# A change to a kernel

A Trainium2 kernel in Tile. Each change is traced through the code before it is run; then its result is given, and at the end why.

## The inputs

From the reference program:

~~~python
kernel_name = 'mk_perceiver_d2_seqx_r4_8e91da'
~~~

The reference program's inputs, by name, type and shape:

~~~text
x: float32 [32, 64, 256]
ctx_1024: float32 [32, 1601, 256]
mask_BxS2_ik0: int32 [32, 1601]
L0_xattn_wq: float32 [256, 256]
L0_xattn_bq: float32 [256]
L0_xattn_wk: float32 [256, 256]
L0_xattn_bk: float32 [256]
L0_xattn_wv: float32 [256, 256]
L0_xattn_bv: float32 [256]
L0_xattn_wo: float32 [256, 256]
L0_xattn_bo: float32 [256]
L0_attn_basis_q: float32 [32, 256]
L0_attn_phase_q: float32 [256, 32]
L0_attn_amp_q: float32 [256, 32]
L0_attn_basis_k: float32 [32, 256]
L0_attn_phase_k: float32 [256, 32]
L0_attn_amp_k: float32 [256, 32]
L0_attn_basis_v: float32 [32, 256]
L0_attn_phase_v: float32 [256, 32]
L0_attn_amp_v: float32 [256, 32]
L0_attn_basis_o: float32 [32, 256]
L0_attn_phase_o: float32 [256, 32]
L0_attn_amp_o: float32 [256, 32]
L0_ffn_Wg: float32 [256, 1]
L0_ffn_Wq: float32 [256, 256]
L0_ffn_Wk: float32 [256, 256]
L0_ffn_Wv: float32 [256, 256]
L0_ffn_Wo: float32 [256, 256]
L1_xattn_q_w: float32 [256, 256]
L1_xattn_q_b: float32 [256]
L1_xattn_k_w: float32 [256, 256]
L1_xattn_k_b: float32 [256]
L1_xattn_v_w: float32 [256, 256]
L1_xattn_v_b: float32 [256]
L1_attn_ln_gamma: float32 [256]
L1_attn_ln_beta: float32 [256]
L1_attn_w_qkv: float32 [256, 3072]
L1_attn_w_out: float32 [1024, 256]
L1_attn_log_temp: float32 [1]
L1_ffn_Wq: float32 [256, 512]
L1_ffn_bq: float32 [512]
L1_ffn_bn_gamma: float32 [64]
L1_ffn_bn_beta: float32 [64]
L1_ffn_sub_key0: float32 [32, 32]
L1_ffn_sub_key1: float32 [32, 32]
L1_ffn_expert_down: float32 [256, 256]
L1_ffn_expert_up: float32 [256, 256]
~~~

## The kernel

This version passes the check below. Parts that the changes do not touch are left out, as marked.

~~~python
# ... lines 1 to 4 stand in the diff
from concourse import bass_isa, mybir
from concourse._compat import with_exitstack
from concourse.masks import make_identity
F32 = mybir.dt.float32
F32R = mybir.dt.float32r
BF16 = mybir.dt.bfloat16
I32 = mybir.dt.int32
AF = mybir.ActivationFunctionType
# ... lines 13 to 15 left out
DRAM = bass.MemoryType.DRAM
P = 128
NB, NQ, D = 32, 64, 256
NT = NB * NQ // P
NTOK = NB * NQ
NG = NB // 4
NK = 1601
NCH = (NK + P - 1) // P
NKP = NCH * P
NKE = 1608
# ... lines 26 to 35 stand in the diff
NEG = -1.0e30
def drain(steps):
    while True:
        try:
# ... lines 40 to 42 left out
class Kernel:
    def __init__(self, ctx, tc, ins, out):
        self.tc, self.nc, self.ins, self.out = tc, tc.nc, ins, out
        self.flip = 0
        nc = self.nc
        self.const = ctx.enter_context(tc.tile_pool(name="const", bufs=1))
# ... lines 49 to 51 left out
        self.identb = self.const.tile([P, P], BF16, tag="identb", name="identb")
        nc.vector.tensor_copy(self.identb, self.ident)
        self.mhalf = self.const.tile([P, 16], F32, tag="mhalf", name="mhalf")
        nc.gpsimd.memset(self.mhalf, -0.5)
        self.sc = ctx.enter_context(tc.tile_pool(name="sa1_sc", bufs=1))
        keep = ctx.enter_context(tc.tile_pool(name="keep", bufs=1, space=DRAM))
# ... lines 58 to 61 left out
    def evac(self, dst, src):
        self.flip ^= 1
        if self.flip:
            self.nc.scalar.copy(dst, src)
# ... lines 66 to 71 left out
        with self.nc.allow_non_contiguous_dma(reason="a bias, once"):
# ... lines 73 to 82 left out
    def load_weight_T(self, pool, ps, name):
        raw = pool.tile([P, 2, D], F32, tag="wraw", name=f"raw_{name}", bufs=2)
# ... lines 85 to 87 left out
            tp = ps.tile([P, 512], F32, tag="mm", name=f"tp_{name}_{ic}")
# ... lines 89 to 94 left out
    def inv_sqrt(self, pool, var, eps, name):
        nc = self.nc
        shape = list(var.shape)
# ... lines 98 to 116 left out
    def layernorm_T(self, pool, ps, dst, name):
        nc = self.nc
        mv, rstd = self.norm_stats(pool, self.X, name)
        for g in range(4):
            xn = pool.tile([P, 4, D], F32, tag="ln_xn", name=f"{name}_xn{g}", bufs=2)
            for i in range(4):
                t = 4 * g + i
                nc.vector.tensor_scalar(
                    xn[:, i, :], self.X[:, t, :], mv[:, t, 0:1], rstd[:, t : t + 1],
                    ALU.subtract, ALU.mult,
                )
            for cc in range(2):
                tp = ps.tile([P, 512], F32, tag="mm", name=f"{name}_tp{g}_{cc}")
# ... lines 130 to 134 left out
    def project(self, ps, w, xT, col, n, name):
        t = ps.tile([P, 512], F32, tag="mm", name=name)
        for cc in range(2):
            self.nc.tensor.matmul(
                t[:, :n], w[:, cc, col : col + P], xT[:, cc, :], start=(cc == 0), stop=(cc == 1)
            )
        return t
    def power(self, pool, v, name):
        nc = self.nc
        shape = list(v.shape)
        y = pool.tile(shape, F32, tag="rq_y", name=f"{name}_y")
        t = pool.tile(shape, F32, tag="rq_t", name=f"{name}_t")
        nc.gpsimd.tensor_tensor(y, v, self.mhalf[:, : shape[1]], ALU.pow)
        nc.gpsimd.tensor_tensor(t, y, y, ALU.mult)
        nc.gpsimd.tensor_tensor(t, t, v, ALU.mult)
        nc.gpsimd.tensor_scalar(t, t, -0.5, 1.5, ALU.mult, ALU.add)
        nc.gpsimd.tensor_tensor(y, y, t, ALU.mult)
        return y
    def rsqrt(self, pool, var, eps, name):
# ... lines 154 to 165 stand in the diff
        shape = list(ph.shape)
        c1 = 6.28125
        c2 = float.fromhex("0x1.fb5p-10")
        c3 = 2.0 * math.pi - c1 - c2
        n = pool.tile(shape, F32, tag=tags[0], name=f"{name}_n")
        r = pool.tile(shape, F32, tag=tags[1], name=f"{name}_r")
        nc.vector.tensor_scalar(n, ph, 1.0 / (2.0 * math.pi), MAGIC, ALU.mult, ALU.add)
        nc.vector.tensor_scalar(n, n, MAGIC, None, ALU.subtract)
# ... lines 174 to 179 left out
    WNAMES = (
# ... lines 181 to 183 left out
    def load_x(self, t, n):
        xin = self.ins["x"].rearrange("b q d -> (b q) d").rearrange("(t p) d -> p t d", p=P)
        self.nc.sync.dma_start(self.X[:, t : t + n, :], xin[:, t : t + n, :])
    def biases(self, wp, n, which):
        b = self.WNAMES[n][3]
        got = []
        for x in which:
# ... lines 191 to 196 stand in the diff
    def stream_setup(self, wp, bg, bank):
# ... lines 198 to 211 stand in the diff
            self.load_natural(ph[:, :, sl], ins[f"L0_attn_phase_{x}"])
            self.load_natural(am[:, :, sl], ins[f"L0_attn_amp_{x}"])
            nc.sync.dma_start(bas[sl], ins[f"L0_attn_basis_{x}"])
            yield
        self.wff = [self.load_weight(wp, f"L0_ffn_W{x}") for x in "qkvo"]
        self.wg = self.load_cols(wp, ins["L0_ffn_Wg"].rearrange("n o -> (n o)"), 2, "wg")
        self.own = wp.tile([P, 4], F32, tag="own", name="own")
# ... lines 219 to 223 left out
        self.blk = wp.tile([P, P], F32, tag="blk", name="blk")
        nc.gpsimd.memset(self.blk, 0.0)
        for h in (slice(0, 64), slice(64, P)):
            nc.gpsimd.memset(self.blk[h, h], 1.0)
        self.blkb = wp.tile([P, P], BF16, tag="blkb", name="blkb")
        nc.vector.tensor_copy(self.blkb, self.blk)
        yield
        self.eye = wp.tile([P, NQ], BF16, tag="eye", name="eye")
        nc.vector.tensor_tensor(self.eye, self.ident[:, :64], self.ident[:, 64:], ALU.add)
        tri = bg.tile([P, P], F32, tag="oT", name="tri")
# ... lines 234 to 238 left out
        self.tri = wp.tile([P, NQ], BF16, tag="tri", name="tri64")
        for h in (slice(0, 64), slice(64, P)):
# ... lines 241 to 250 left out
        tp = bank("set_wt")
# ... lines 252 to 255 left out
        tp = bank("set_wo")
# ... lines 257 to 263 left out
        tp = bank("set_bt")
# ... lines 265 to 313 left out
            t = bg.tile([P, D], F32, tag="sp", name=f"sa1_{x}_t")
# ... lines 315 to 331 left out
    def weight_max(self, bg, which, got):
        nc = self.nc
        for i, (src, _) in enumerate(self.weight_pieces(which)):
            shape = [P] + list(src.shape)[1:]
            w = bg.tile(shape, F32, tag="sp", name=f"{which}_a{i}")
# ... lines 337 to 344 left out
    def weight_grid(self, which, got, bank):
        part = self.part_max(self.sc, got, f"{which}_am")
# ... lines 347 to 352 left out
    def weight_round(self, bg, which):
        nc = self.nc
        for i, (src, dst) in enumerate(self.weight_pieces(which)):
            shape = [P] + list(src.shape)[1:]
            w = bg.tile(shape, F32, tag="sp", name=f"{which}_b{i}")
# ... lines 358 to 369 left out
    def twice_normed(self, small, bg, t):
        nc = self.nc
        h = bg.tile([P, D], F32, tag="sp", name=f"sa1_h{t}")
        for i, src in enumerate((self.X[:, t, :], h)):
# ... lines 374 to 376 left out
            nc.vector.bn_stats(st[:, 0, :], src)
# ... lines 378 to 381 left out
            nc.vector.tensor_scalar(h, src, mv[:, 0, 0:1], rstd, ALU.subtract, ALU.mult)
# ... lines 383 to 394 left out
    def stream(self):
        nc, tc, ins = self.nc, self.tc, self.ins
        with ExitStack() as ctx:
            def pool(tag, bufs=1, **kw):
                return ctx.enter_context(tc.tile_pool(name=f"st_{tag}", bufs=bufs, **kw))
            wp = pool("wp")
            dram = pool("dram", space=DRAM)
            inp = pool("in", 2)
            kq = pool("kq")
            kp_ = pool("kst")
            vp_ = pool("v")
            pt = pool("pt", 3)
# ... lines 407 to 413 stand in the diff
            ps_a = pool("psa", 1, space=PSUM)
            ctx.enter_context(tc.manual_schedule())
            self.rows = dram.tile([NB, NKP], BF16, tag="rows", name="rows")
            self.wscale = {}
            acc = ps_a.tile([P, 8, NQ], F32, tag="acc", name="acc")
# ... lines 419 to 426 stand in the diff
                return ps_m.tile([P, 512], F32, tag="mm", name=name)
            def normed(g, name):
                x = self.X[:, 2 * g : 2 * g + 2, :]
                st = small.tile([P, 2, 6], F32, tag="st", name=f"{name}_st{g}")
# ... lines 431 to 438 left out
                for t in range(2):
                    nc.vector.tensor_scalar(
                        xn[:, t, :], x[:, t, :], mv[:, t, 0:1], rstd[:, t : t + 1],
                        ALU.subtract, ALU.mult,
                    )
                yield
                tp = bank(f"{name}_xt{g}")
# ... lines 446 to 451 left out
                xT = bg.tile([P, 2, 2 * P], F32, tag="xT", name=f"{name}_xT{g}")
                nc.scalar.copy(xT, tp.rearrange("p (c n) -> p c n", c=2))
                yield
                return xT
            def project(dst, w, xT, name):
                t = bank(name).rearrange("p (c n) -> p c n", c=2)
                for oc in range(2):
                    for cc in range(2):
                        nc.tensor.matmul(
                            t[:, oc, :], w[:, cc, oc * P : (oc + 1) * P], xT[:, cc, :],
# ... lines 462 to 465 left out
            def queries(n, g):
                name = f"xa{n}"
                if g == 0 and n == 1:
                    self.load_natural(self.wq, ins[self.WNAMES[n][0]])
                xT = yield from normed(g, name)
                qp = project(None, self.wq, xT, f"{name}_qp{g}")
# ... lines 472 to 480 left out
                nc.gpsimd.tensor_tensor(qf, qf, qs[:, 0], ALU.subtract)
                yield
                nc.vector.tensor_copy(qs[:, 1], qf)
                nc.gpsimd.tensor_tensor(qs[:, 2], qf, qs[:, 1], ALU.subtract)
# ... lines 485 to 487 left out
                qd = dq.tile([3, D, 2 * P], BF16, tag="qd", name=f"{name}_qd{g}")
                nc.sync.dma_start(qd.rearrange("s (c p) n -> p s c n", p=P), qs)
                waiting[0] = True
# ... lines 491 to 508 stand in the diff
                        tp[:, 4 * q4 : 4 * q4 + 4, :].rearrange("p h d -> p (h d)"),
                        raw[:, 2 * q4 : 2 * q4 + 2, :].rearrange("p b q -> p (b q)"), self.ident,
# ... lines 511 to 533 stand in the diff
            def finish(n, t):
                name = f"xa{n}_{t}"
                raw = bg.tile([P, 8, NQ], F32, tag="fraw", name=f"{name}_raw")
                nc.scalar.copy(raw, acc)
                yield
                yield
                o = yield from heads_out(raw, name, raw[:, :4])
                nc.vector.tensor_tensor(o, o, self.bv[n], ALU.add)
# ... lines 542 to 546 left out
                oT = yield from flipped(o, name, raw[:, 4:])
                ao = bank(f"{name}_ao")
                for c in range(2):
                    nc.tensor.matmul(
                        ao[:, :D], oT[:, c, :], self.wo[:, c, :], start=(c == 0), stop=(c == 1)
                    )
                nc.vector.tensor_tensor(o, ao[:, :D], self.bo, ALU.add)
                nc.vector.tensor_tensor(x, x, o, ALU.add)
                yield
            def attention(g, name, qT, kT, mask, out):
# ... lines 557 to 569 left out
                for t in range(2):
# ... lines 571 to 573 left out
                    for s in range(2):
                        sp = bank(f"{name}_s{g}_{t}_{s}").rearrange(
# ... lines 576 to 593 left out
                        sp = sp.rearrange("p c h k -> p (c h) k")
                        mx = small.tile([P, 8], F32, tag="mx8", name=f"{name}_mx{g}_{t}_{s}")
                        nc.vector.tensor_reduce(mx, sp, AX.X, ALU.max)
                        nc.vector.tensor_tensor(
                            e[:, s], sp, mx.unsqueeze(2).to_broadcast([P, 8, NQ]), ALU.subtract
# ... lines 599 to 603 left out
                    for s in range(2):
                        tp = bank(f"{name}_tp{g}_{t}_{s}").rearrange("p (a n) -> p a n", n=P)
# ... lines 606 to 611 left out
                        nc.scalar.copy(pT[:, 4 * s : 4 * s + 4, :], tp)
                        yield
                    av = bank(f"{name}_av{g}_{t}").rearrange("p (s q) -> p s q", q=NQ)
                    for b in range(2):
                        for q4 in range(4):
                            for hh in range(4):
                                j = hh % 2
                                r = slice(64 * j, 64 * j + 64)
                                pp = 4 * (q4 % 2 ^ b) + 2 * (q4 // 2) + hh // 2
                                nc.tensor.matmul(
                                    av[32 * hh : 32 * hh + 32, 2 * q4 + b, :],
                                    self.v2[r, 2 * t + b, (4 * q4 + hh) // 2, :],
                                    pT[r, pp, 64 * b : 64 * b + 64], start=True, stop=True,
                                )
# ... lines 626 to 633 stand in the diff
                nc_ = len(w)
                for b in range(4):
                    for j in range(2):
                        for cc in range(nc_):
                            nc.tensor.matmul(
                                vp[64 * j : 64 * j + 64, b, :],
                                xT[cc][:, b * NQ : (b + 1) * NQ],
# ... lines 641 to 643 left out
                nc.scalar.copy(
                    self.v2[:, :, :, :16], vp.rearrange("p b (a d) -> p b a d", d=16)
                )
            def self0(g):
                xT = yield from normed(g, "sa0")
                rp = bank(f"sa0_rp{g}")
                for cc in range(2):
                    nc.tensor.matmul(
                        rp[: 3 * NH, : 2 * P], self.basT[:, cc, : 3 * NH], xT[:, cc, :],
                        start=(cc == 0), stop=(cc == 1),
                    )
                rT = bg.tile([3 * NH, 2 * P], F32, tag="oT", name=f"sa0_rT{g}")
                nc.scalar.copy(rT, rp[: 3 * NH, : 2 * P])
                yield
                qp = bank(f"sa0_qp{g}").rearrange("p (c n) -> p c n", c=2)
                for c in range(2):
                    nc.tensor.matmul(
                        qp[:, c, :], self.wT[:NH, c * P : (c + 1) * P], rT[:NH],
# ... lines 662 to 677 left out
                def out(t, oT):
                    rp = bank(f"sa0_ro{g}_{t}")
# ... lines 680 to 693 left out
            def ffn0(g):
                xT = yield from normed(g, "ff0")
# ... lines 696 to 702 left out
                def two(tag):
# ... lines 704 to 788 left out
            def load(i, raw=None):
                if raw is None:
                    raw = inp.tile([P, 2, KG], F32, tag="raw", name=f"raw{i}", bufs=3)
# ... lines 792 to 799 left out
            def split(i):
                raw, n = raws.pop(i), 2 * width(i)
                hi = inp.tile([P, 2, KG], F32R, tag="chi", name=f"chi{i}", bufs=3)
                lo = inp.tile([P, 2, KG], F32R, tag="clo", name=f"clo{i}", bufs=3)
# ... lines 804 to 808 left out
            kds, vs, ksts, cuts, loads, due = {}, {}, {}, [], [], []
# ... lines 810 to 819 left out
            def tick(b=-1):
                if b < 0:
                    due[:], rest = loads[:], due[:]
                    del loads[:]
                    for one in rest:
                        one()
                left = 2
                for one in list(cuts):
                    work = one[1] == "work"
                    if one[0] > b and work:
                        if left == 0:
                            continue
                        left -= 1
                    while True:
                        one[1] = next(one[2], None)
                        if one[1] is None:
                            cuts.remove(one)
                        if one[1] is None or one[0] > b:
# ... lines 838 to 840 left out
            def parted(i, x, quick):
# ... lines 842 to 846 left out
                nc.scalar.copy(ks[:, 0, :, :m], x)
                eng.tensor_tensor(x, x, ks[:, 0, :, :m], ALU.subtract)
                eng.tensor_tensor(ks[:, 2, :, :m], x, upper(x), ALU.subtract)
                if not quick:
                    yield "wait"
                    yield "work"
                nc.scalar.copy(ks[:, 1, :, :m], upper(x))
# ... lines 854 to 860 stand in the diff
                p, tag, k = (inp, "raw", 3) if n else (bg, ("kz", "kT")[x - 1], 1)
                raw = p.tile([P, 2, D], F32, tag=tag, name=f"wraw{n}_{x}", bufs=k)
# ... lines 863 to 869 stand in the diff
                parts = {0: split(0)}
                wk, wv = cut(wraw.pop(), 0, 1), None
                turn = len(seq) // 2
                def keys(i):
                    m = 2 * width(i)
# ... lines 875 to 882 stand in the diff
                    for oc in range(2):
                        j = 0
                        for w, x in ((0, hi), (1, hi), (0, lo)):
                            for cc in range(2):
# ... lines 887 to 891 left out
                    for oc in range(2):
                        nc.vector.tensor_scalar(
                            r[:, oc, :m], kp[:, oc, :m], self.bk[n][:, oc : oc + 1], None,
# ... lines 895 to 897 left out
                    cuts.append([seq[i][0][0], next(steps), steps, i])
                    return 12 * m
                def values(i):
                    hi, lo = parts.pop(i)
# ... lines 902 to 905 left out
                    for j, (b, c) in enumerate(seq[i]):
                        vs[b, c] = v[:, j]
                    vp = bank(f"vp{i}").rearrange("p (i d) -> p i d", i=2)
                    for i1 in range(2):
                        o = slice(i1 * w_, (i1 + 1) * w_)
                        j = 0
                        for cc in range(2):
                            for x, w in ((hi, 0), (hi, 1), (lo, 0)):
# ... lines 914 to 918 left out
                    nc.scalar.copy(
# ... lines 920 to 922 left out
                def fetched(i):
                    if i < len(seq) and i not in raws and i not in parts:
                        raws[i] = None
                        loads.append(lambda: loaded(i))
                def loaded(i):
                    through(NEVER, i - 1 if i == turn + 2 else i - 3)
                    raws[i] = load(i)
                def through(b, i):
                    for one in [x for x in cuts if x[0] == b and x[3] <= i]:
                        for _ in one[2]:
                            pass
                        cuts.remove(one)
                def second(x):
# ... lines 936 to 941 stand in the diff
                parts[1] = split(1)
                two = []
                for i in range(len(seq)):
                    through(NEVER, i)
                    for b in range(2 * NB):
                        through(b, i - 3)
                    yield keys(i)
                    if i + 2 < len(seq):
                        cuts.append([NEVER, "work", halved(i + 2), i + 2])
                    if i == 0:
                        wv = cut(wraw.pop(), 0, 2)
                    if i == turn - 2:
                        loads.append(lambda: second(1))
                    elif i == turn - 1:
                        wk = cut(two[0], 1, 1)
                        loads.append(lambda: second(2))
                        fetched(i + 3)
                    elif i == turn:
                        wv = cut(two[1], 1, 2)
                        fetched(i + 3)
                        fetched(i + 4)
                    elif i < 2 or i > 5:
# ... lines 964 to 966 left out
            def fetch(u):
                b, q4 = divmod(u, 4)
                while keyed.get(b, 0) < NCH:
                    made[0] += next(proj)
# ... lines 971 to 993 stand in the diff
                ksts[u] = k
            def tokens(u):
                b, q4 = divmod(u, 4)
                return qsts[b // 4], 4 * q4, slice((b % 4) * NQ, (b % 4 + 1) * NQ)
            def maxima(u):
                q, h0, tok = tokens(u)
                k = ksts[u]
                mx = small.tile([P, 2, 4], F32, tag="mx", name=f"mx{u}")
                for g, (k0, n) in enumerate(NATGROUPS):
                    sp = [bank(f"sp{u}_{a}_{g}") for a in range(2)]
                    for a in range(2):
                        r = slice(64 * a, 64 * a + 64)
# ... lines 1006 to 1012 stand in the diff
                            mx[:, a, g : g + 1], sp[a][:, :n], AX.X, ALU.max
                        )
                    if g < 3:
                        yield
                neg = small.tile([P, 2], F32, tag="neg", name=f"neg{u}")
                nc.vector.tensor_reduce(neg, mx, AX.X, ALU.max, negate=True)
                mm = small.tile([P, 2, 2], BF16, tag="mm", name=f"mm{u}")
# ... lines 1020 to 1035 stand in the diff
                k = ksts[u]
                two = min(2, NCH - 2 * i)
                m = min(P, NK - 2 * i * P)
                sp = ps_t.tile([P, 2, 4, NQ], F32, tag="tp", name=f"tp{u}_{i}")
                for c in range(two):
# ... lines 1041 to 1047 stand in the diff
                nc.scalar.activation(e[:m, :two], sp[:m, :two], AF.Exp)
                return e
            def weighted(u, i, e):
                b, q4 = divmod(u, 4)
                slot = 2 * q4 + b % 2
                for c in range(2 * i, min(2 * i + 2, NCH)):
                    m = min(P, NK - c * P)
                    for h in range(4):
                        nc.tensor.matmul(
                            acc[32 * h : 32 * h + 17, slot, :], vs[b, c][:m, 4 * q4 + h, :],
                            e[:m, c - 2 * i, h, :], start=(c == 0), stop=(c == NCH - 1),
                        )
            NU = 2 * NB * 4
            proj = projections()
            made = [0]
            def keys_values(target, slack=0.0):
                while made[0] < target * PER_BATCH and (
                    banks[0] < 2 or made[0] < (target - slack) * PER_BATCH
                ):
                    got = next(proj, None)
                    if got is None:
                        return
                    made[0] += got
            ends, spare, groups, current = [], [], [], []
            def prepare():
                for which, n in (("L1_attn_w_qkv", 24), ("L1_attn_w_out", 8)):
                    got = self.sc.tile([P, n], F32, tag=f"wm{n}", name=f"{which}_m")
                    yield from self.weight_max(bg, which, got)
                    yield from self.weight_grid(which, got, bank)
                    yield from self.weight_round(bg, which)
                yield from self.temperature()
            def end_step():
                for queue in (ends, spare):
                    while queue:
                        n, t, steps = queue[0]
                        if next(steps, True) is None:
                            return
                        queue.pop(0)
                        if n == 1:
                            spare.append((2, t, self.twice_normed(small, bg, t)))
                        elif n == 0 and t % 2 == 1:
                            g = t // 2
                            groups.append((128 + 16 * g - 2, self0(g)))
                            groups.append((128 + 16 * g - 1, ffn0(g)))
            def group_step():
                while current or groups:
                    if not current:
                        groups.sort(key=lambda x: x[0])
                        current.append(groups.pop(0)[1])
                    if next(current[0], True) is None:
                        return
                    current.pop()
            raws = {0: load(0)}
            wraw = [weight(0, 1)]
            self.bk = self.biases(wp, 0, "k")
            raws[1] = load(1)
            wraw.insert(0, weight(0, 2))
            self.load_x(0, 2)
# ... lines 1106 to 1132 stand in the diff
                    made[0] += next(proj)
                    tick()
            banks_made(1)
            for _ in range(2):
# ... lines 1137 to 1141 left out
            assert waiting[0]
# ... lines 1143 to 1149 left out
            for i, _ in enumerate(maxima(0)):
                if i < 4:
                    banks_made(1)
            groups.append((15, self.stream_setup(wp, bg, bank)))
            late = []
            for u in range(NU):
# ... lines 1156 to 1161 stand in the diff
                    groups.append((u + 15, queries(*divmod((u + 15) // 16, NG))))
                if u + 2 < NU and u + 2 not in ksts:
                    fetch(u + 2)
                nat = maxima(u + 1) if u + 1 < NU else iter(())
                for i, js in enumerate(((0, 1, 2), (3, 4), (5, 6))):
                    for _ in range((2, 2, 0)[i]):
                        next(nat, None)
                    for done in late:
                        weighted(*done)
                        if done[1] == 6 and done[0] % 8 == 7:
                            n, t = divmod(done[0] // 8, NT)
                            ends.append((n, t, finish(n, t)))
                            next(ends[-1][2])
# ... lines 1175 to 1195 left out
    def part_max(self, pool, cols, name):
        part = pool.tile([P, 1], F32, tag="am_part", name=f"{name}_part")
        self.nc.vector.tensor_reduce(part, cols, AX.X, ALU.max)
        return part
    def spread_max(self, pool, part, name, bank):
        got = pool.tile([P, 1], F32, tag=name, name=name)
        tp = bank(f"{name}_all")[:, :P]
        self.nc.tensor.matmul(tp, part.to_broadcast([P, P]), self.ident, start=True, stop=True)
# ... lines 1204 to 1234 left out
    def exact_exp(self, pool, x, name):
# ... lines 1236 to 1240 left out
        hi = 0.693359375
# ... lines 1242 to 1255 left out
    def l1_self(self, one, qk):
        nc, tc, sc = self.nc, self.tc, self.sc
        temp = self.temp
        with ExitStack() as ctx:
            keep = ctx.enter_context(tc.tile_pool(name="sa1_keep", bufs=1))
            small = ctx.enter_context(tc.tile_pool(name="sa1_small", bufs=2))
# ... lines 1262 to 1274 left out
            def two(name, tags=(0, 1, 2, 3)):
# ... lines 1276 to 1416 left out
            rows = rz.rearrange("p t j a -> p t (j a)")
# ... lines 1418 to 1592 left out
    NE, NKEY, PAD = 256, 32, 36
    SENT, HIT = -1.0e30, 1.0e30
    PRODUCTS = {1: 4, 7: 5, 10: 6, 11: 7}
    def pk_setup(self, one, psum):
        nc, ins, NKEY = self.nc, self.ins, self.NKEY
        def tile(name, shape):
            return one.tile(shape, F32, tag=name, name=f"pk_{name}")
# ... lines 1600 to 1607 left out
        raw = tile("raw", [P, 2, D])
# ... lines 1609 to 1642 left out
        tp = psum("pk_kt")
# ... lines 1644 to 1646 left out
        tp = psum("pk_dt")
# ... lines 1648 to 1662 left out
    def pk_front(self, ctx, qk, add, two):
        nc, tc = self.nc, self.tc
        small = ctx.enter_context(tc.tile_pool(name="pk_fs", bufs=2))
        work = ctx.enter_context(tc.tile_pool(name="pk_fw", bufs=2))
# ... lines 1667 to 1680 left out
        def normed(t, n, got=None):
# ... lines 1682 to 1693 left out
            for i in range(n):
                nc.scalar.activation(
                    xn[:, i, :], self.X[:, t + i, :], AF.Identity,
                    bias=off[:, i : i + 1], scale=rstd[:, i : i + 1],
                )
            return xn
        def flipped(t, n, xn):
            tp = banks(f"pk_xt{t}")
            for cc in range(2):
                for i in range(n):
                    nc.tensor.transpose(
                        tp[:, cc, i * P : (i + 1) * P], xn[:, i, cc * P : (cc + 1) * P],
                        self.ident,
                    )
            nc.scalar.copy(hT[:, :, t * P : (t + n) * P], tp[:, :, : n * P])
# ... lines 1709 to 1738 left out
        for g in range(4):
# ... lines 1740 to 1749 left out
            if g == 0:
                add(12, 4)
                got = stats(12, 4)
# ... lines 1753 to 1756 left out
        def one(name):
            return small.tile([P, 1], F32, tag=name, name=f"pk_{name}")
# ... lines 1759 to 1783 left out
    def l1_ffn(self, hT, qT, G):
        nc, tc = self.nc, self.tc
        NE, NKEY, PAD, SENT, HIT = self.NE, self.NKEY, self.PAD, self.SENT, self.HIT
        with ExitStack() as ctx:
            big = ctx.enter_context(tc.tile_pool(name="pk_big", bufs=1))
            small = ctx.enter_context(tc.tile_pool(name="pk_small", bufs=2))
            work = ctx.enter_context(tc.tile_pool(name="pk_w", bufs=2))
# ... lines 1791 to 1796 left out
            def bank(name, tag):
                return psum.tile([P, 512], F32, tag=tag, name=name, bufs=1 + (tag in "bce"))
# ... lines 1799 to 1830 left out
            def scores(t):
                sp = bank(f"pk_sp{t}", "b")
# ... lines 1833 to 1837 left out
                raw = work.tile([P, 16, NKEY], F32, tag="sraw", name=f"pk_sraw{t}")
# ... lines 1839 to 1932 left out
            raws, nps, ws, prs, wps, aTs, ops = {}, {}, {}, {}, {}, {}, {}
# ... lines 1934 to 1996 left out
    def run(self):
        self.stream()
        with self.tc.tile_pool(name="pk_one", bufs=1) as one, self.tc.manual_schedule():
# ... lines 2000 to 2004 left out
def kernel(**inputs):
# ... lines 2006 to 2009 left out
    arrays, ins = {}, {}
    for name, value in inputs.items():
# ... lines 2012 to 2014 left out
        elif name in ("L1_xattn_q_w", "L1_xattn_k_w", "L1_xattn_v_w"):
# ... lines 2016 to 2018 left out
        ins[name] = nc.dram_tensor(
# ... lines 2020 to 2026 left out
~~~

## The check

Each version is built for the chip and then run in the instruction-level simulator with its race detector on. The run must end, and the outputs must be finite and agree with the reference within bounds. A version can fail by a data race, a semaphore race, a deadlock, NaN or inf, wrong values, a read of memory that it has not written, or a refusal by the build. The simulator fills memory that was never written with NaN and refuses most reads of bytes that still belong to an earlier tile. Tile gives a tile its slot at its first write; tiles of one tag take their slots in the order in which the code first writes them, while other ready work may be reordered; a deadlock over slots is found when the kernel is built.

## Change 1, to the kernel above

~~~diff
--- before.py
+++ after.py
@@ -1,4 +1,5 @@
 import math
+from itertools import product
 from contextlib import ExitStack
 import concourse.bass as bass
 import concourse.tile as tile
@@ -26,10 +27,8 @@
 KG = 2 * P
 MLAST = NKE - (NCH - 1) * P
 NATGROUPS = [(0, 401), (401, 400), (801, 400), (1201, 400)]
-ROWS = [slice(r + a, r + b, c) for r in (0, 64) for a, b, c in ((0, 32, 2), (1, 32, 2), (35, 51, 1))]
-MAXR, MASKR = slice(96, 98), slice(34, 99, 64)
-PARTS = ((0, 0), (0, 2), (1, 1), (0, 0), (2, 0), (1, 1))
-QPARTS = ((0, 2), (1, 0), (0, 1), (2, 0), (0, 1), (1, 0))
+FIRST, SECOND, THIRD = slice(0, 32, 2), slice(1, 32, 2), slice(33, 64, 2)
+MAXR, MASKR, ZERO = 32, 36, 40
 NH = 32
 INNER = 1024
 MAGIC = 12582912.0
@@ -154,12 +153,25 @@
         v = pool.tile(list(var.shape), F32, tag="rq_v", name=f"{name}_v")
         self.nc.gpsimd.tensor_scalar(v, var, eps, None, ALU.add)
         return self.power(pool, v, name)
-    def split_fp32r(self, pool, src, name, tag):
+    def split_fp32r(self, pool, src, name, tag, keys):
         nc = self.nc
-        hi = pool.tile(list(src.shape), F32R, tag=f"{tag}_hi", name=f"{name}_hi")
-        lo = pool.tile(list(src.shape), F32R, tag=f"{tag}_lo", name=f"{name}_lo")
-        nc.vector.tensor_copy(hi, src)
-        nc.vector.tensor_tensor(lo, src, hi.bitcast(F32), ALU.subtract)
+        hi = pool.tile([P, 2, D], F32R, tag=f"{tag}_hi", name=f"{name}_hi")
+        lo = pool.tile([P, 2, D], F32R, tag=f"{tag}_lo", name=f"{name}_lo")
+        views = [(src, hi, lo)]
+        if keys:
+            views = [
+                (
+                    src.rearrange("p c (q j a d) -> p a (c q) d j", j=2, a=2, d=16)[:, a],
+                    *(
+                        x.rearrange("p c (q d a j) -> p a (c q) d j", a=2, j=2, d=16)[:, a]
+                        for x in (hi, lo)
+                    ),
+                )
+                for a in range(2)
+            ]
+        for src, h, l in views:
+            nc.vector.tensor_copy(h, src)
+            nc.vector.tensor_tensor(l, src, h.bitcast(F32), ALU.subtract)
         return hi, lo
     def cosine(self, pool, dst, ph, name, tags):
         nc = self.nc
@@ -191,6 +203,17 @@
             full = self.ins[b % x if n else b + x]
             if x == "v":
                 got.append(self.load_row(wp, full, D, f"b{x}{n}"))
+            elif x == "k":
+                t = wp.tile([P, 2], F32, tag=f"bk{n}", name=f"bk{n}")
+                with self.nc.allow_non_contiguous_dma(reason="a bias, once"):
+                    for q, a, j in product(range(2), repeat=3):
+                        (self.nc.sync if n else self.nc.scalar).dma_start(
+                            t[64 * q + 2 * a + j : 64 * q + 64 : 4],
+                            full.rearrange("(c q j a d) -> q j a d c", q=2, j=2, a=2, d=16)[
+                                q, j, a
+                            ],
+                        )
+                got.append(t)
             else:
                 got.append(self.load_cols(wp, full, 2, f"b{x}{n}"))
         return got
@@ -198,14 +221,14 @@
         nc, ins = self.nc, self.ins
         self.wo = self.load_weight(wp, "L0_xattn_wo")
         self.bo = self.load_row(wp, ins["L0_xattn_bo"], D, "bo0")
-        for n, x in ((0, "v"), (1, "q"), (1, "k"), (1, "v")):
+        for n, x in ((0, "v"), (1, "q"), (1, "k")):
             dict(q=self.bq, k=self.bk, v=self.bv)[x].extend(self.biases(wp, n, x))
         yield
         self.wT = wp.tile([P, D], F32, tag="wT", name="wT")
         self.woT = wp.tile([NH, D], F32, tag="woT", name="woT")
         self.basT = wp.tile([P, 2, P], F32, tag="basT", name="basT")
         ph = bg.tile([P, 2, 4 * NH], F32, tag="kz", name="ph")
-        am = bg.tile([P, 2, 4 * NH], F32, tag="o", name="am")
+        am = bg.tile([P, 2, 4 * NH], F32, tag="xT", name="am")
         bas = bg.tile([P, D], F32, tag="kT", name="bas")
         for i, x in enumerate("qkvo"):
             sl = slice(i * NH, (i + 1) * NH)
@@ -407,7 +430,7 @@
             small = pool("s", 4)
             work = pool("w", 2)
             bg = pool("bg", 1)
-            dkv = pool("dk", 4, space=DRAM)
+            dkv = pool("dk", space=DRAM)
             dq = pool("dq", 2, space=DRAM)
             ps_t = pool("pst", 2, space=PSUM)
             ps_m = pool("psm", 5, space=PSUM)
@@ -419,8 +442,10 @@
             nc.vector.memset(acc, 0.0)
             def layer(b):
                 return b // NB
-            def parity(x):
-                return x.rearrange("p (j a) n -> a p j n", a=2)
+            def parity(x, a):
+                return x.rearrange("p (j a) n -> a p j n", a=2)[a]
+            def halves(x):
+                return x.rearrange("(r p) h n -> r p h n", r=2)
             banks = [0]
             def bank(name):
                 banks[0] += 1
@@ -491,18 +516,22 @@
                 yield
                 yield
                 q = qring[g % 2]
-                for x, (r, two) in enumerate(zip(ROWS, QPARTS)):
-                    for a, part in enumerate(two):
+                qh = halves(q)
+                for a in range(2):
+                    for r, rows, part in (
+                        (a, FIRST, 0), (1 - a, FIRST, 2), (a, SECOND, 1), (1 - a, SECOND, 0),
+                        (a, THIRD, 0), (1 - a, THIRD, 1),
+                    ):
                         nc.sync.dma_start(
-                            parity(q[r])[a],
+                            parity(qh[r, rows], a),
                             qd[part].rearrange("(j a d) n -> a d j n", a=2, d=16)[a],
                         )
-                    if x % 2:
-                        yield
-                nc.sync.dma_start(q[MAXR], q[51:53])
+                        if r != a:
+                            yield
+                nc.sync.dma_start(q[MAXR : P : 64], q[ZERO : P : 64])
                 qsts[NG * n + g] = q
                 yield
-            def heads_out(raw, name, o=None):
+            def heads_out(raw, name, o):
                 tp = bank(f"{name}_ot").rearrange("p (h d) -> p h d", d=32)
                 for q4 in range(4):
                     nc.tensor.transpose(
@@ -511,23 +540,17 @@
                     )
                 rs = small.tile([P, 16], F32, tag="rs", name=f"{name}_rc")
                 nc.vector.reciprocal(rs, tp[:, :, 16])
-                if o is None:
-                    o = bg.tile([P, 16, 16], F32, tag="o", name=f"{name}_o")
-                else:
-                    o = o.rearrange("p a (h d) -> p (a h) d", d=16)
+                o = o.rearrange("p a (h d) -> p (a h) d", d=16)
                 nc.vector.tensor_tensor(
                     o, tp[:, :, :16], rs.unsqueeze(2).to_broadcast([P, 16, 16]), ALU.mult
                 )
                 yield
                 return o.rearrange("p h d -> p (h d)")
-            def flipped(o, name, oT=None):
+            def flipped(o, name, oT):
                 tp = bank(f"{name}_oT").rearrange("p (c n) -> p c n", n=P)
                 for c in range(2):
                     nc.tensor.transpose(tp[:, c, :], o[:, c * P : (c + 1) * P], self.ident)
-                if oT is None:
-                    oT = bg.tile([P, 2, P], F32, tag="oT", name=f"{name}_oTs")
-                else:
-                    oT = oT.rearrange("p (c a) n -> p c (a n)", c=2)
+                oT = oT.rearrange("p (c a) n -> p c (a n)", c=2)
                 nc.scalar.copy(oT, tp[:, :2, :])
                 yield
                 return oT
@@ -626,8 +649,8 @@
                     raw = bg.tile([P, 8, NQ], F32, tag="kz", name=f"{name}_raw{g}_{t}")
                     nc.scalar.copy(raw, av)
                     yield
-                    o = yield from heads_out(raw, f"{name}_{g}_{t}")
-                    oT = yield from flipped(o, f"{name}_{g}_{t}")
+                    o = yield from heads_out(raw, f"{name}_{g}_{t}", raw[:, :4])
+                    oT = yield from flipped(o, f"{name}_{g}_{t}", raw[:, 4:])
                     yield from out(t, oT)
             def values(g, name, xT, w, cols):
                 vp = bank(f"{name}_v{g}").rearrange("p (b n) -> p b n", n=P)
@@ -854,7 +877,9 @@
                 yield "store"
                 for b, k0, n, o in spans(i):
                     nc.sync.dma_start(
-                        kds[b][:, :, k0 : k0 + n].rearrange("s (c p) n -> p s c n", p=P),
+                        kds[b].rearrange("s (c q) (h n) -> (q h) s c n", c=2, h=4)[
+                            :, :, :, k0 : k0 + n
+                        ],
                         ks[:, :, :, o : o + n],
                     )
             def weight(n, x):
@@ -863,7 +888,7 @@
                 self.load_natural(raw, ins[self.WNAMES[n][x]])
                 return raw
             def cut(raw, n, x):
-                return self.split_fp32r(wp, raw, f"w{n}_{x}", f"w{x}")
+                return self.split_fp32r(wp, raw, f"w{n}_{x}", f"w{x}", x == 1)
             keyed = {}
             NEVER = 2 * NB
             def projections():
@@ -875,8 +900,7 @@
                     hi, lo = parts[i]
                     n = layer(seq[i][0][0])
                     for b, _ in seq[i]:
-                        if b not in kds:
-                            kds[b] = dkv.tile([3, D, NKP], BF16, tag="kd", name=f"kd{b}")
+                        kds[b] = kdring[b % 4]
                         keyed[b] = keyed.get(b, 0) + 1
                     r = work.tile([P, 2, KG], F32, tag="kr", name=f"kr{i}", bufs=3)
                     kp = bank(f"kp{i}").rearrange("p (c n) -> p c n", c=2)
@@ -936,6 +960,11 @@
                     through(NEVER, turn - 2 + x)
                     two.append(weight(1, x))
                 def halved(i):
+                    if raws[i] is None:
+                        left = due + loads
+                        del due[:], loads[:]
+                        for one in left:
+                            one()
                     parts[i] = split(i)
                     return
                     yield
@@ -971,23 +1000,24 @@
                 tick(b)
                 k = kring[u % 3]
                 if u == 2:
-                    for r in (slice(32, 35), slice(51, 64), slice(96, 99), slice(115, P)):
-                        nc.sync.dma_start(k[r], kring[0][r])
-                for r, two in zip(ROWS, PARTS):
-                    rows = [
-                        kds[b][part, 64 * q4 : 64 * q4 + 64, :NKE] for part in two
-                    ]
-                    if two[0] == two[1]:
-                        nc.sync.dma_start(k[r], rows[0].rearrange("(h d) n -> d h n", d=16))
-                        continue
-                    for a, x in enumerate(rows):
+                    for r in (32, 96):
+                        nc.sync.dma_start(k[r : r + 32 : 4], kring[0][r : r + 32 : 4])
+                kh = halves(k).rearrange("r p (a j) n -> r a p (j n)", a=2)
+                d = kds[b][:, 16 * q4 : 16 * q4 + 16]
+                for rows, part in ((FIRST, 0), (THIRD, 1)):
+                    for r in range(2):
                         nc.sync.dma_start(
-                            parity(k[r])[a],
-                            x.rearrange("(j a d) n -> a d j n", a=2, d=16)[a],
+                            halves(k)[r, rows].rearrange("p h n -> p (h n)"), d[part]
+                        )
+                for a in range(2):
+                    for r in range(2):
+                        nc.sync.dma_start(
+                            kh[r, a, SECOND],
+                            d[0 if r == a else 2, :, 2 * a * NKP : 2 * a * NKP + 2 * NKP],
                         )
                 if layer(b) == 1:
                     nc.sync.dma_start(
-                        k[MASKR],
+                        k[MASKR : P : 64, :, :NKE],
                         self.rows[b % NB, :NKE].unsqueeze(0).unsqueeze(0)
                         .to_broadcast([2, 4, NKE]),
                     )
@@ -1006,7 +1036,7 @@
                         for j in range(2):
                             nc.tensor.matmul(
                                 sp[a][64 * j : 64 * j + 64, :n], q[r, h0 + 2 * j + a, tok],
-                                k[r, 2 * j + a, k0 : k0 + n], start=True, stop=True,
+                                k[r, 2 * a + j, k0 : k0 + n], start=True, stop=True,
                             )
                     for a in range(2):
                         nc.vector.tensor_reduce(
@@ -1020,16 +1050,19 @@
                 nc.vector.tensor_copy(mm[:, :, 0], neg)
                 nc.vector.tensor_tensor(mm[:, :, 1], neg, mm[:, :, 0], ALU.subtract)
                 yield
-                rp = ps_t.tile([P, 512], F32, tag="tp", name=f"rp{u}")
+                rp = bank(f"rp{u}")
                 for a in range(2):
-                    nc.tensor.matmul(
-                        rp[MAXR, a * P : (a + 1) * P], mm[:, a, :], self.identb,
-                        start=True, stop=True,
-                    )
-                nc.scalar.copy(
-                    parity(q[MAXR, h0 : h0 + 4, tok]).rearrange("a p j n -> p a j n"),
-                    rp[MAXR, : 2 * P].rearrange("p (a j n) -> p a j n", a=2, n=NQ),
-                )
+                    for x in range(2):
+                        r = MAXR + 64 * x
+                        nc.tensor.matmul(
+                            rp[r : r + 1, a * P : (a + 1) * P], mm[:, a, x : x + 1],
+                            self.identb, start=True, stop=True,
+                        )
+                for r in (slice(MAXR, MAXR + 1), slice(MAXR + 64, MAXR + 65)):
+                    nc.scalar.copy(
+                        q[r, h0 : h0 + 4, tok].rearrange("p (j a) n -> p a j n", a=2),
+                        rp[r, : 2 * P].rearrange("p (a j n) -> p a j n", a=2, n=NQ),
+                    )
                 yield
             def probabilities(u, i):
                 q, h0, tok = tokens(u)
@@ -1041,7 +1074,7 @@
                     k0 = (2 * i + c) * P
                     for h in range(4):
                         nc.tensor.matmul(
-                            sp[:m, c, h, :], k[:, h, k0 : k0 + m], q[:, h0 + h, tok],
+                            sp[:m, c, h, :], k[:, 2 * (h % 2) + h // 2, k0 : k0 + m], q[:, h0 + h, tok],
                             start=True, stop=True,
                         )
                 e = pt.tile([P, 2, 4, NQ], F32, tag="e", name=f"e{u}_{i}")
@@ -1106,27 +1139,36 @@
             self.wq = wp.tile([P, 2, D], F32, tag="wq", name="wq")
             self.load_natural(self.wq, ins[self.WNAMES[0][0]])
             self.bq, self.bv = self.biases(wp, 0, "q"), []
-            kring = [kp_.tile([P, 4, NKE], BF16, tag=f"kst{r}", name=f"kst{r}") for r in range(3)]
+            kring = [kp_.tile([P, 4, NKP], BF16, tag=f"kst{r}", name=f"kst{r}") for r in range(3)]
             qring = [kq.tile([P, 16, 2 * P], BF16, tag=f"qst{r}", name=f"qst{r}") for r in range(2)]
             for k in kring[:2]:
                 nc.gpsimd.memset(k, 0.0)
-                nc.gpsimd.memset(k[MAXR], 1.0)
+                for r in (MAXR, MAXR + 64):
+                    nc.gpsimd.memset(k[r : r + 1], 1.0)
             for q in qring:
                 nc.gpsimd.memset(q, 0.0)
                 for a in range(2):
+                    r = 64 * a + 32
                     nc.gpsimd.memset(
-                        q[32 + 64 * a : 35 + 64 * a].rearrange("p (j a) n -> p j a n", a=2)[:, :, a],
-                        1.0,
-                    )
+                        q[r : r + 5].rearrange("p (j a) n -> p j a n", a=2)[:, :, a], 1.0
+                    )
+            kdring = [
+                dkv.tile([3, 4 * 16, 4 * NKP], BF16, tag=f"kd{r}", name=f"kd{r}") for r in range(4)
+            ]
             early = kring[2].rearrange("p h n -> p (h n)").bitcast(F32)
             for i in range(6):
                 raws[2 + i] = load(
                     2 + i,
                     early[:, i * 2 * KG : (i + 1) * 2 * KG].rearrange("p (c n) -> p c n", c=2),
                 )
-            pad = bg.tile([NB, NKP - NK], BF16, tag="e", name="pad")
+            pad = bg.tile([P, 6, NKP - NK], BF16, tag="e", name="pad")
             nc.vector.memset(pad, 0.0)
-            nc.sync.dma_start(self.rows[:, NK:], pad)
+            nc.sync.dma_start(self.rows[:, NK:], pad[:NB, 0])
+            for kd in kdring:
+                nc.sync.dma_start(
+                    kd.rearrange("s (c q) (h n) -> (q h) (s c) n", c=2, h=4)[:, :, NKE:],
+                    pad[:, :, : NKP - NKE],
+                )
             steps = queries(0, 0)
             def banks_made(n):
                 for _ in range(n):
@@ -1156,6 +1198,13 @@
                 b, q4 = divmod(u, 4)
                 if u in (2, 3, 4):
                     self.load_x(1 << (u - 1), 1 << (u - 1))
+                if u == 133:
+                    assert not ends
+                    nc.sync.dma_start(
+                        self.bo,
+                        ins[self.WNAMES[1][3] % "v"].unsqueeze(0).to_broadcast([P, D]),
+                    )
+                    self.bv.append(self.bo)
                 if u in (8, 132):
                     spare.append((2, 0, prepare() if u == 8 else self.affine_grids(bg)))
                 if u % 16 == 1 and u + 15 < NU:
~~~

### Trace

1. The hunks, in order.
   - Import of `product`.
   - Row constants: `FIRST` 0,2..30, `SECOND` 1,3..31, `THIRD` 33,35..63 in each half of 64, and `MAXR` 32, `MASKR` 36, `ZERO` 40.
   - `split_fp32r` permutes the key weight columns.
   - `biases` loads `bk` by eight small DMAs.
   - `stream_setup` drops L1 `bv` and moves `am` to tag `xT`.
   - `dkv` becomes four fixed tiles.
   - `parity` is redefined and `halves` added, and the q row DMAs are rewritten.
   - `heads_out` and `flipped` always work inside `raw`, so tag `o` goes.
   - The `kds` store has a new layout, and `halved` flushes pending loads.
   - `fetch` fills k by new DMAs, with a new copy at `u == 2`.
   - `maxima` and `probabilities` use new head slots. `rp` moves to `bank`, on partitions 32 and 96.
   - `kring` widens to NKP, the memsets change, and `pad` fills the kd tails.
   - At `u == 133`, `self.bo` is reloaded with the L1 value bias.

2. Does the weight permutation match its readers? The source column is 64q+32j+16a+d, which is head 4q+2j+a. The destination column is 64q+4d+2a+j. Each view has free dims (c q)=8, d=16, j=2: three free dims, which fits the vector engine's 3-D patterns. With oc = q//2, the output partition is 64(q%2)+4d+2a+j. The bias slice `t[64 * q + 2 * a + j : 64 * q + 64 : 4]` has 16 rows at 64q+4d+2a+j, filled from `[q, j, a]` as [d, c]. The two agree.

3. Does the kd layout match? In `"s (c q) (h n) -> (q h) s c n"` with c=2, h=4, partition p goes to row 32c+p//4 and slot p%4. For global q4 that is row 16·q4+d and slot 2a+j. The q stride of 4·NKP is four h strides, so the merge is legal. `kds[b][:, 16 * q4 : 16 * q4 + 16]` takes those rows. `maxima` reads slot 2a+j for head 2j+a, and `probabilities` reads `2 * (h % 2) + h // 2`. Heads 0,1,2,3 give slots 0,2,1,3, which is right.

4. Do the part pairings survive? Old FIRST pairs for r=0 were q (0,2) with k (0,0). The new code writes q part 0 where r==a, part 2 elsewhere, and k part 0. SECOND: q gets 1 at r==a and 0 elsewhere, k gets 0 at r==a and 2 elsewhere, as in the old tables. THIRD: q 0/1 and k 1. All products match.

5. Max and mask rows. k rows 32 and 96 are 1.0. q rows 32 and 96 are reset from rows 40 and 104, which the q memset left at zero. `rp` rows 32 and 96 are one-row matmul outputs starting at legal column tiles, copied into the q rows of the same number. Mask row 36+64a meets q ones at parity a, because `q[r : r + 5]` covers 32..36. That memset also leaves 1.0 in q row 34 (and 98 for the other parity). Rows 33 and 35 are overwritten by `THIRD`. Row 34 therefore depends on k row 34 being zero.

6. Is k row 34 zero in every ring slot? `for k in kring[:2]` memsets slots 0 and 1 only. Slot 2 serves first as `early`, and six `load` calls go into views that span 6·512 = 3072 of its 3328 fp32 words on the partitions. At `u == 2` the repair is `k[r : r + 32 : 4]` from `kring[0]` for r in (32, 96), that is, rows 32,36,40,...,60 and 96,...,124. The remaining DMAs write 0..31 and the odd rows 33..63 of each half. Rows 34,38,42,...,62 and 98,102,...,126 are written by none of them. The old copy, slices 32:35 and 51:64 beside the `ROWS` range 35:51, covered every row. The new one misses eight rows per half.

7. What do those rows hold at the first read? `maxima(2)` uses `kring[2 % 3]`, slot 2, and contracts rows `slice(64 * a, 64 * a + 64)`, with slots 0..3 and columns 0..400 in the first group. Those bytes are mostly fp32 input words read as bf16 pairs. The low halves are mantissa bits taken as a bf16, so with full-precision inputs about one in 256 has exponent 255, a NaN or inf. The q rows 38,42,... are zero, but NaN times 0 is NaN. Row 34 meets a q of 1.0 as well, so even finite garbage changes the scores.

8. The case of inputs whose low halves happen to be harmless. Words 3072..3327 are bf16 6144..6655, or slot 3 (6144 − 3·1664 = 1152) columns 1152..1663. On rows 34, 38, ... nothing ever writes these, and the simulator fill is NaN. The third and fourth groups, columns 801..1600, read them in `maxima(2)`. A failure arises on either path. The rows belong to the live tile `kst2`, so no earlier tile's ownership is involved. Later trips (u=5, 8, ...) reuse the slot with the same rows still unrepaired.

9. Does anything fail earlier, at build or in order?
   - SBUF grows by 3·4·56·2 = 1344 bytes for kring, against 1024 saved for bv1 and 1024 for tag `o`. No net growth.
   - `pad` is 6·63·2 = 756 bytes in tag `e`. Its tail DMA is [128, 6, 56] on both sides.
   - `early` needs 3072 of 3328 words.
   - kd reuse at b%4 has a depth of four. Tile orders write after read on the same tile.

10. Remaining places. `halved` calls `loaded`, whose `through(NEVER, i - 3)` could re-enter a running generator only if a load three steps ahead is pending while its own is still unrun; the lines that set the fetch distance are left out. `assert not ends` at u=133 comes about five units after the last layer-0 finish begins; the step calls are left out. The `self.bo` reload follows its layer-0 readers under the dependency tracking. Whether `finish` with n=1 returns before its `bo` add is in lines 542 to 546, left out.

11. Weighing. The unrepaired rows of `kring[2]` are met on every schedule at unit 2, giving NaN scores that, if nothing stops them first, pass through the exp into the outputs. It could be classed as a never-written read because of the tail columns, but stale input halves in the first group should produce NaN before that. Wrong finite values would need harmless contents throughout. The forecast is NaN or inf.

Verdict before the run: it produces NaN or inf (chance of passing: 5 in 100).

### Result

The version produced NaN or inf.

~~~text
NonfiniteError: kst2_186 has 4 nan elements, 0.015586034912718203%
~~~

## Trying a fix

Steps 6 and 7 found it. `kst2` is slot 2 of `kring`; 4 elements at 0.015586 percent means a 64 by 401 operand, the first `NATGROUPS` read in `maxima(2)`. The step-4 copy at `u == 2` leaves rows 34, 38, ..., 62 and 98, ..., 126 holding words from `early`.

~~~diff
--- before.py
+++ after.py
@@ -1002,5 +1002,5 @@
                 if u == 2:
                     for r in (32, 96):
-                        nc.sync.dma_start(k[r : r + 32 : 4], kring[0][r : r + 32 : 4])
+                        nc.sync.dma_start(k[r : r + 32 : 2], kring[0][r : r + 32 : 2])
                 kh = halves(k).rearrange("r p (a j) n -> r a p (j n)", a=2)
                 d = kds[b][:, 16 * q4 : 16 * q4 + 16]
~~~

With step 2 the copy covers all 16 even rows from 32 and from 96; `FIRST`, `SECOND` and `THIRD` cover the other 96. In `kring[0]` those even rows hold 1.0 at 32 and 96 and zero elsewhere, over all NKP columns. No space is added. The remaining risk is a later fault that the NaN hid: `assert not ends`, the reload of `self.bo`, or the flush in `halved`. A pass is likely. Chance of passing: 88 in 100.

The patched version passed the check.

The patched version passed in the simulator, and no chip ran it. The patch cures the fault: with step 2 the copy writes all 32 even rows that `FIRST`, `SECOND` and `THIRD` leave in the upper part of each half. It adds no wait and gives up no part of the change. The tail columns of step 8 lie in the same rows and are mended with them.

## Why change 1 failed

The deciding rule comes from the code: `maxima` contracts all 64 rows of a half, so a row that no product needs must still hold finite values, and zero where q holds 1.0. The kernel before the change also began slot 2 as `early`, but there the `u == 2` slices 32:35, 51:64, 96:99 and 115:P, with 35:51 and 99:115 of `ROWS`, left no row out.

A chip would be harmed too: q row 34 holds 1.0 for one parity and row 98 for the other, so leftover bits enter the scores.

The trace in hindsight. The forecast was right. Step 6 decided it, by listing the rows that the new copy misses: eight per half, which recounts correctly, as does column 1152 in step 8. The operand size bears out the order that step 11 expected: the first group fails before the unwritten tail columns of step 8 are read. The spread into the outputs in step 11 was not run, since the check stopped at `kst2_186`. The pass of the patched version bears out, in the simulator, the pairings and layouts of steps 2 to 5. It also shows that the doubts of step 10 about `halved` and `assert not ends` did not stop the run. The condition that step 10 gives for `halved` is too narrow, though: `loaded(turn + 2)` calls `through(NEVER, turn + 1)`, one step back and not three, and the pending loads that `halved` flushes may also hold `second(x)`, which calls `through(NEVER, turn - 2 + x)`. Either could re-enter a running `halved` without a load three steps ahead; whether such a load is ever pending there rests in part on left-out lines.

To carry over. When row constants of a ring buffer change, list for each slot, above all one first used as scratch, which of the contracted rows are written before the first matmul; a strided repair copy must cover every row that the other DMAs leave.
